# A change to a kernel

A Trainium2 kernel in raw Bass. Each change is traced through the code before it is run; then its result is given, and at the end why.

## The inputs

The reference program's inputs, by name, type and shape:

~~~text
x: float32 [6250, 128]
src: int32 [206250]
dst: int32 [206250]
edge_weight: float32 [206250]
L0_gnn_W: float32 [128, 128]
L0_gnn_W_gate: float32 [128, 1]
L0_gnn_b_gate: float32 [1]
L1_gnn_W: float32 [128, 128]
L1_gnn_b: float32 [128]
L2_gnn_W_msg: float32 [256, 128]
L2_gnn_b_msg: float32 [128]
L2_gnn_W_upd: float32 [256, 128]
L2_gnn_b_upd: float32 [128]
L3_gnn_hyperedge_weight: float32 [6250]
L3_gnn_W: float32 [128, 128]
L3_gnn_b: float32 [128]
L3_gnn_gamma: float32 [128]
L3_gnn_beta: float32 [128]
~~~

## The kernel

This version passes the check below. Parts that the changes do not touch are left out, as marked.

~~~python
from contextlib import ExitStack
import concourse.bass as bass
import numpy as np
from concourse import mybir
from concourse.bass import IndirectOffsetOnAxis
F32, I32, BF16, F16 = mybir.dt.float32, mybir.dt.int32, mybir.dt.bfloat16, mybir.dt.float16
ALU = mybir.AluOpType
ACT = mybir.ActivationFunctionType
AX = mybir.AxisListType
P = 128
NODES, EDGES = 6250, 206250
TILES = -(-NODES // P)
LAST = NODES - (TILES - 1) * P
WD = 2
WCOLS = WD * TILES
GROUPS = 25
WINDOWS = GROUPS * P
HOT = 8
TILE_HOTS = P // WD // HOT
HALF = HOT // 2
# ... lines 21 to 35 stand in the diff
W_UP, H_UP = 256.0, 64.0
W_MAX, W0_MAX = 2.0, 4.0
SET = 7
# ... lines 39 to 43 left out
def row(t, j):
    if isinstance(j, int):
        return t[:, j]
    return t[:, bass.ds(j, 1)].rearrange("p a f -> p (a f)")
# ... lines 48 to 51 left out
def on(j, lag=0):
    return not isinstance(j, int) or 0 <= j - lag < TILES
def later(j, n):
    return not isinstance(j, int) or j >= n
# ... lines 56 to 59 left out
def tiles_loop(eng, body, lag):
    peel = SLOTS + 1
    for j in range(peel):
        body(j, 0, j)
    with eng.Fori(0, (TILES - peel) // SLOTS) as k:
        for u in range(SLOTS):
# ... lines 66 to 71 stand in the diff
    return (b, c, u - 2) if u >= 2 else (1 - b, c - 1, u + HALVES - 2)
class Chain:
    def __init__(self, eng, sem, start=0):
        self.eng, self.sem, self.start, self.n = eng, sem, start, 0
    def __call__(self, ins):
# ... lines 77 to 82 stand in the diff
        sems = {}
        def s(name):
            if name not in sems:
                sems[name] = ctx.enter_context(nc.semaphore(name))
            return sems[name]
        place = [16512]
        def at(name, shape, dt, offset):
            size = int(np.prod(shape[1:])) * ESIZE[dt]
            return nc.alloc_sbuf_tensor_at(name, shape, dt, offset=offset), offset + -(-size // 32) * 32
        def keep(name, shape, dt):
            t, place[0] = at(name, shape, dt, place[0])
            return t
# ... lines 95 to 101 stand in the diff
        ident = keep("ident", [P, P], F32)
        minus16 = keep("minus16", [P, P], F16)
        w0g = keep("w0g", [P, P + 1], F32)
        w1t = keep("w1t", [P, P], F32)
        w3s = keep("w3s", [P, P], F32)
        w_h = keep("w_h", [P, 2, P], F32)
        w_s = keep("w_s", [P, P], F32)
        b1s = keep("b1s", [P, P], F32)
        bus = keep("bus", [P, P], F32)
        bmu = keep("bmu", [P, P], F32)
        cols = keep("cols", [P, 8], F32)
        stats = keep("stats", [P, TILES, 6], F32)
        mv = keep("mv", [P, TILES, 2], F32)
        rstd = keep("rstd", [P, TILES], F32)
        nmr = keep("nmr", [P, TILES], F32)
# ... lines 117 to 119 left out
        hyp = keep("hyp", [P, TILES], F32)
        t49 = keep("t49", [P, 3, TILES], F32)
        small = keep("small", [P, SLOTS, 8], F32)
        flag = keep("flag", [P, 1], I32)
        fin = keep("fin", [P, 8], F32)
        base0 = place[0]
        meta, o = at("meta", [P, 2, WINDOWS // 2, 2], F16, base0)
        meta_w, o = at("meta_w", [P, WINDOWS // 2, WEIGHTS, 2], F16, o)
        iota_r, o = at("iota_r", [P, P, 2], F16, o)
        iota_c, o = at("iota_c", [P, TILES, WD, 2], F16, o)
        base1 = o
# ... lines 131 to 170 stand in the diff
        Hb, o = at("Hb", [P, TILES, PARTS], F16, o)
        a_pairs, _ = at("a_pairs", [P, SLOTS // 2, TILES, 2, P], F16, o)
# ... lines 173 to 178 left out
        hnew, o = at("hnew", [P, SLOTS, 2, P], F32, o)
        stat, o = at("stat", [P, SLOTS, 6], F32, o)
        mvs, o = at("mvs", [P, SLOTS, 2], F32, o)
        sds, o = at("sds", [P, SLOTS], F32, o)
        hbig, o2 = at("hbig", [P, 2, SET, P], F32, o)
        dbig, _ = at("dbig", [P, 2, SET, P], F32, o2)
# ... lines 185 to 187 left out
        rows_all, g = at("rows_all", [P, TILES, WIDE], F32, g)
# ... lines 189 to 196 left out
        dinv, g = at("dinv", [P, TILES], F32, g)
        assert g <= nc.sbuf_usable_end, g
        OT, _ = at("OT", [P, TILES, P], F32, base0)
        ps = ctx.enter_context(nc.psum_tensor("ps", [P, 8, 512], F32))
        def a_slot(ph, c, i):
            if ph == 4:
                return a_turned[:, c % SLOTS, i]
            return a_pairs[:, pair_at(ph, c) % 3, i, c % 2]
        def vec(ap):
            return ap.rearrange("(a b) -> a b", a=1)
# ... lines 207 to 216 left out
        def counts_stored(eng):
            eng.wait_ge(s("filled"), 16)
            eng.wait_ge(s("stored0"), 16 * 25)
# ... lines 220 to 233 stand in the diff
                           (cols[:, 0:1], bm.rearrange("(a b) -> a b", b=1)), (cols[:, 1:2], b3.rearrange("(a b) -> a b", b=1)),
                           (cols[:, 2:3], gamma.rearrange("(a b) -> a b", b=1)), (cols[:, 3:4], beta.rearrange("(a b) -> a b", b=1))):
                sp.dma_start(to, of).then_inc(s("weights_in"), 16)
# ... lines 237 to 255 stand in the diff
                        sp.wait_ge(s("four_done"), (j - 1) * FOURS)
                    for a, done in enumerate(("hi_done", "lo_done")):
                        part = slice(a * P, (a + 1) * P)
                        sp.wait_ge(s(done), (j + 1) * HALVES)
                        sp.dma_start(g_in[:, b, part], slab(g_dram, j)[:, part]).then_inc(s(f"g_loaded{b}"), 16)
# ... lines 261 to 296 left out
            for g in range(6):
                sp.wait_ge(s("x_out"), 8 * (g + 1))
                sp.dma_start(out[g * 8 * P:(g + 1) * 8 * P].rearrange("(i p) f -> p i f", p=P), X[:, g * 8:(g + 1) * 8, :]).then_inc(s("out_stored"), 16)
            sp.wait_ge(s("x_out"), TILES)
            sp.dma_start(out[(TILES - 1) * P:NODES], X[0:LAST, TILES - 1, :]).then_inc(s("out_stored"), 16)
            sp.wait_ge(s("out_stored"), 16 * 7)
# ... lines 303 to 337 stand in the diff
                    pool.wait_ge(s("g_table"), 16 * (ph + 1))
                    with pool.Fori(0, CHUNKS):
                        pool.wait_ge(s("g_pick"), 1)
                        pool.sem_clear(s("g_pick"))
                        g.indirect_dma_start(out=picked[:], out_offset=None, in_=h_dram,
                                             in_offset=IndirectOffsetOnAxis(ap=pick[:, 0:1], axis=0)).then_inc(s(f"g_picked{ph}"), 16)
            branch(pool, layers)
# ... lines 345 to 388 stand in the diff
                    with pe.Fori(0, TILES) as j:
                        pe.wait_ge(s("g_hot"), (c + ph * CHUNKS) * TILES + j + 1)
                        mm(ps[:, 0, 0:WIDE], one_hot[:], picked[:], start=True, stop=True).then_inc(s("g_mm"), 1)
# ... lines 392 to 490 left out
            def last_step(j, k, c):
                if on(j):
# ... lines 493 to 495 left out
                    tr(ps[:, 4 + c % 2, 0:P], hrow[:, c % SLOTS], ident[:]).then_inc(s("y_turned"), 1)
            tiles_loop(pe, last_step, 0)
# ... lines 498 to 555 stand in the diff
                v.tensor_tensor(t49[:, 0], half(1), half(4), ALU.add)
                v.tensor_tensor(t49[:, 1], half(1), half(4), ALU.subtract)
# ... lines 558 to 563 left out
                v.scalar_tensor_tensor(nmr[:], t49[:, 0], -0.5, rstd[:], ALU.mult, ALU.mult).then_inc(s("normed"), 1)
            dve.wait_ge(s("x_in"), 32)
# ... lines 566 to 607 stand in the diff
                c(v.tensor_scalar(t49[:, 1], indeg[:], 0.0, None, ALU.is_gt))
                c(v.reciprocal(t49[:, 2], t49[:, 0]))
                c(v.tensor_tensor(binv[:], t49[:, 2], t49[:, 1], ALU.mult))
            def general_sum(ph):
                to, of = (0, 1) if ph in (0, 4) else (1, 0)
# ... lines 613 to 631 left out
            def layers(general):
# ... lines 633 to 660 left out
                if general:
# ... lines 662 to 668 stand in the diff
                else:
                    dve.wait_ge(s("g_parts"), SET)
# ... lines 671 to 691 left out
                def next_rows(ph, j, c):
                    at_ = lambda n: (j - n, (c - n) % SLOTS)
                    part = lambda to, t, a, z: to[:, t, a:z] if isinstance(t, int) else to[:, bass.ds(t, 1), a:z].rearrange("p a f -> p (a f)")
                    col = lambda to, t: to[:, t:t + 1] if isinstance(t, int) else to[:, bass.ds(t, 1)]
# ... lines 696 to 721 stand in the diff
                        dve.wait_ge(s("stats"), ph + 1)
# ... lines 723 to 729 left out
                        else:
# ... lines 731 to 735 left out
                            c1(v.tensor_tensor(t49[:, 0], hyp[:], Hb[:, :, 2 * P], ALU.subtract))
# ... lines 737 to 743 stand in the diff
                        if ph == 3:
                            v.tensor_copy(rows_all[:, :, P], hyp[:])
                            v.tensor_tensor(rows_all[:, :, 0:P], acc[:, :, 0:P], binv[:].unsqueeze(2).to_broadcast([P, TILES, P]), ALU.mult).then_inc(s("g_rows_all"), 1)
# ... lines 747 to 753 left out
                    def step(j, k, c, ph=ph):
# ... lines 755 to 793 left out
                        if ph in (1, 2) and on(j, 2):
# ... lines 795 to 801 left out
                            else:
# ... lines 803 to 808 left out
                                last = v.tensor_tensor(row(X, t), row(X, t), bus[:], ALU.add)
                            if general:
                                last.then_inc(s(f"dve_g{ph}"), 1)
# ... lines 812 to 819 stand in the diff
                    if ph == 1 and not general:
# ... lines 821 to 823 left out
            flat = OT[:].rearrange("p i n -> p (i n)")
# ... lines 825 to 835 left out
            v.tensor_tensor(fin[:, 7:8], cols[:, 3:4], fin[:, 6:7], ALU.subtract).then_inc(s("batch"), 1)
# ... lines 837 to 842 left out
        def _(act):
            a = nc.scalar
            def std(ph):
                act.wait_ge(s("var"), ph + 1)
                a.activation(t49[:, 1], t49[:, 1], ACT.Sqrt).then_inc(s("std"), 1)
                act.wait_ge(s("normed"), ph + 1)
# ... lines 849 to 869 stand in the diff
                    a.copy(stage[:, b, 2, :, u * SET_COLS:(u + 1) * SET_COLS], of).then_inc(s("lo_done"), 1)
                def build(j, k, c):
                    b, n = c % 2, k * (SLOTS // 2) + c // 2
                    for u in range(HALVES):
# ... lines 874 to 882 left out
                        bank = 2 * unit_at(c, u)
# ... lines 884 to 905 stand in the diff
                        lo = to[:, t, P:2 * P] if isinstance(t, int) else to[:, bass.ds(t, 1), P:2 * P].rearrange("p a f -> p (a f)")
                        a.activation(lo, hnew[:, z, 1], ACT.Copy, scale=LOW).then_inc(s(f"h_ready{ph + 1}"), 1)
# ... lines 908 to 987 left out
~~~

## The check

Each version is built for the chip and then run in the instruction-level simulator with its race detector on. The run must end, and the outputs must be finite and agree with the reference within bounds. A version can fail by a data race, a semaphore race, a deadlock, NaN or inf, wrong values, a read of memory that it has not written, or a refusal by the build. The simulator fills memory that was never written with NaN and refuses most reads of bytes that still belong to an earlier tile.

## Change 1, to the kernel above

~~~diff
--- before.py
+++ after.py
@@ -21,15 +21,21 @@
 PAIRS = HOT // 2
 WEIGHTS = 2
 ALIGN = 16
-SAMPLES = 101
+SAMPLES = 102
 RUN = ALIGN * SAMPLES
 ROWS = P * SAMPLES
-PADDED = ROWS * ALIGN + P
+BLOCKS = P // ALIGN
+FILLED = EDGES // RUN
 NO_NODE = 16384
 FITS = P // ALIGN - 1
 LOW = 2048.0
 WIDE = P + 2
 CHUNKS = -(-EDGES // P)
+PADDED = CHUNKS * P
+BATCH = 4
+BATCHES = -(-GROUPS // BATCH)
+LOT_BANKS = (3, 6, 7)
+THREE = -(-TILES // 3)
 PARTS = 2 * P + 2
 EPS = 1e-5
 SLOTS = 6
@@ -66,6 +72,8 @@
             body(k * SLOTS + (peel + u), k, peel + u)
     for j in range(TILES, TILES + lag):
         body(j, 0, j)
+def batch(m):
+    return range(m * BATCH, min(m * BATCH + BATCH, GROUPS))
 def unit_at(c, u):
     return (c + u) % 3
 def before_at(b, c, u):
@@ -77,6 +85,12 @@
         self.n += 1
         ins.then_inc(self.sem, 1)
         self.eng.wait_ge(self.sem, self.start + self.n)
+    def mark(self, ins):
+        self.n += 1
+        ins.then_inc(self.sem, 1)
+        return self.start + self.n
+    def wait(self, n):
+        self.eng.wait_ge(self.sem, n)
 def gnn_kernel(nc, x, src, dst, edge_weight, w0, wg0, bg0, w1, b1, wm, bm, wu, bu, hyper, w3, b3, gamma, beta, out):
     ctx = ExitStack()
     with ctx:
@@ -95,7 +109,7 @@
         src_pad = nc.dram_tensor("src_pad", (PADDED,), I32).ap()
         dst_pad = nc.dram_tensor("dst_pad", (PADDED,), I32).ap()
         w_pad = nc.dram_tensor("w_pad", (PADDED,), I32).ap()
-        table = nc.dram_tensor("edge_table", (ROWS, 3 * P), I32).ap()
+        table = nc.dram_tensor("edge_table", (ROWS, 3 * ALIGN), I32).ap()
         by_source = nc.dram_tensor("counts_by_source", (TILES, P, (TILES + 1) * P), F16).ap()
         g_dram = nc.dram_tensor("gated_parts", (TILES, P, 2 * P), F16).ap()
         X = keep("X", [P, TILES, P], F32)
@@ -131,40 +145,45 @@
         hot_r, o = at("hot_r", [P, 2, PAIRS, P, 2], F16, o)
         hot_c, o = at("hot_c", [P, 2, PAIRS, 1 + WEIGHTS, WCOLS, 2], F16, o)
         stage, o = at("stage", [P, 2, 1 + WEIGHTS, TILES, P], F16, o)
+        wt_at = o
         wt, o = at("wt", [P, 2, WEIGHTS, TILES, P], F16, o)
         g_in, o = at("g_in", [P, 2, 2 * P], F16, o)
         assert o <= nc.sbuf_usable_end, o
         H0, o = at("H0", [P, TILES, P], F32, base1)
         assert o <= base0 + 60 * 1024
+        tab, r = at("tab", [P, SAMPLES, 3, ALIGN], I32, o)
+        hot_b, r = at("hot_b", [P, SAMPLES // 2, P, 2], BF16, r)
+        hot_g, r = at("hot_g", [P, SAMPLES // 2, GROUPS, 2], BF16, r)
+        rec, _ = at("rec", [P, GROUPS, BLOCKS, 3, ALIGN], I32, o)
+        assert _ <= r
+        hs0, r = at("hs0", [P, SLOTS, P], F32, r)
+        hts0, r = at("hts0", [P, SLOTS, P], F32, r)
+        wraw, r = at("wraw", [P, 7, P], F32, r)
+        io_b, r = at("io_b", [P, P, 2], BF16, r)
+        before, r = at("before", [P, P], F32, r)
+        ones, r = at("ones", [P, P], F32, r)
+        diff, r = at("diff", [P, P], I32, r)
+        hrows, r = at("hrows", [P, P], F32, r)
+        assert r <= wt_at, (r, wt_at)
+        G, o = at("G", [P, TILES, 2, P], F16, wt_at)
         dst_run, o = at("dst_run", [P, RUN + 1], I32, o)
-        w_run, o = at("w_run", [P, RUN], I32, o)
-        g_tmp, o = at("g_tmp", [P, SET, P], F32, o)
-        w_lim, o = at("w_lim", [P, 4], F32, o)
-        viol, o = at("viol", [P, RUN], BF16, o)
+        w_run, o = at("w_run", [P, RUN], F32, o)
+        src_run, o = at("src_run", [P, RUN], I32, o)
+        viol, _ = at("viol", [P, RUN], BF16, o)
+        ri, o = at("ri", [P, 2, BATCH, P], I32, o)
+        assert _ <= o
         smp, o = at("smp", [P, 2, SAMPLES], I32, o)
         smpf, o = at("smpf", [P, 2, SAMPLES], BF16, o)
-        G, _ = at("G", [P, TILES, 2, P], F16, o)
-        hot_b, o = at("hot_b", [P, SAMPLES, P], BF16, o)
-        assert _ <= o
-        hot_g, o = at("hot_g", [P, SAMPLES, GROUPS], BF16, o)
-        io_b, o = at("io_b", [P, P], BF16, o)
-        before, o = at("before", [P, P], F32, o)
-        ones, o = at("ones", [P, P], F32, o)
+        pre, o = at("pre", [P, 3, BATCH, P], F32, o)
+        w_lim, o = at("w_lim", [P, 4], F32, o)
         hist, o = at("hist", [P, GROUPS], F32, o)
         tot, o = at("tot", [P, 3, GROUPS], F32, o)
         bad, o = at("bad", [P, 8], F32, o)
         first, o = at("first", [P, GROUPS], I32, o)
         basei, o = at("basei", [P, GROUPS], I32, o)
         basef, o = at("basef", [P, GROUPS], F32, o)
-        diff, o = at("diff", [P, P], I32, o)
-        rec, o = at("rec", [P, GROUPS, 3 * P], I32, o)
-        ri, o = at("ri", [P, 5, 2, P], I32, o)
-        pre, o = at("pre", [P, 5, 3, P], F32, o)
+        gates, o = at("gates", [P, 3 * THREE], F32, o)
         pad_rows, o = at("pad_rows", [1, 2, PADDED - EDGES], I32, o)
-        wraw, o = at("wraw", [P, 7, P], F32, o)
-        hrows, o = at("hrows", [P, P], F32, o)
-        hs0, o = at("hs0", [P, SLOTS, P], F32, o)
-        hts0, o = at("hts0", [P, SLOTS, P], F32, o)
         assert o <= nc.sbuf_usable_end, o
         h_dram = nc.dram_tensor("gathered_rows", (TILES * P, WIDE), F32).ap()
         Ha, o = at("Ha", [P, TILES, PARTS], F16, base0)
@@ -220,14 +239,15 @@
             eng.wait_ge(s("stored1"), 16 * 24)
         @block.sync
         def _(sp):
-            for a, b in ((dst, dst_pad), (src, src_pad), (edge_weight.bitcast(I32), w_pad)):
-                sp.dma_start(b[0:EDGES].rearrange("(a b) -> a b", a=15), a.rearrange("(a b) -> a b", a=15)).then_inc(s("pad_in"), 16)
-            sp.wait_ge(s("pads"), 2)
-            for k, b in ((1, dst_pad), (0, src_pad), (0, w_pad)):
-                sp.dma_start(vec(b[EDGES:PADDED]), pad_rows[0:1, k, :]).then_inc(s("pad_in"), 16)
-            sp.dma_start(X[:, 0:TILES - 1, :], x[0:(TILES - 1) * P].rearrange("(i p) f -> p i f", p=P)).then_inc(s("x_in"), 16)
-            sp.wait_ge(s("x_zero"), 1)
-            sp.dma_start(X[0:LAST, TILES - 1, :], x[(TILES - 1) * P:NODES]).then_inc(s("x_in"), 16)
+            def run_in(to, of, over, done, nth):
+                tail = P - P // 4
+                sp.dma_start(to[0:tail, 0:RUN + over], bass.AP(of.tensor, 0, [[RUN, tail], [1, RUN + over]])).then_inc(s(done), 16)
+                sp.wait_ge(s("run_pads"), nth)
+                sp.dma_start(to[tail:FILLED, 0:RUN + over], bass.AP(of.tensor, tail * RUN, [[RUN, FILLED - tail], [1, RUN + over]])).then_inc(s(done), 16)
+                sp.dma_start(to[FILLED:FILLED + 1, 0:EDGES - FILLED * RUN], vec(of[FILLED * RUN:EDGES])).then_inc(s(done), 16)
+            run_in(dst_run, dst, 1, "dst_in", 1)
+            run_in(w_run, edge_weight, 0, "w_in", 2)
+            run_in(src_run, src, 0, "src_in", 3)
             for to, of in ((w0g[:, 0:P], w0), (w0g[:, P:P + 1], wg0), (w3s[:], w3), (w_h[:, 0], wu[0:P]),
                            (wraw[:, 0], w1), (wraw[:, 1], wm[0:P]), (wraw[:, 2], wm[P:2 * P]), (wraw[:, 3], wu[P:2 * P]),
                            (b1s[:], spread(b1, P)), (bus[:], spread(bu, P)), (cols[:, 4:5], spread(bg0, 1)),
@@ -237,19 +257,25 @@
             sp.wait_ge(s("x_zero"), 2)
             sp.dma_start(hrows[0:TILES - 1, :], hyper[0:(TILES - 1) * P].rearrange("(i p) -> i p", p=P)).then_inc(s("weights_in"), 16)
             sp.dma_start(hrows[TILES - 1:TILES, 0:LAST], vec(hyper[(TILES - 1) * P:NODES])).then_inc(s("weights_in"), 16)
-            sp.wait_ge(s("pad_in"), 96)
-            sp.dma_start(dst_run[:], bass.AP(dst_pad.tensor, 0, [[RUN, P], [1, RUN + 1]])).then_inc(s("dst_in"), 16)
-            sp.dma_start(w_run[:], bass.AP(w_pad.tensor, 0, [[RUN, P], [1, RUN]])).then_inc(s("w_in"), 16)
-            for k, b in enumerate((src_pad, dst_pad, w_pad)):
-                sp.dma_start(table[:, k * P:(k + 1) * P], bass.AP(b.tensor, 0, [[ALIGN, ROWS], [1, P]])).then_inc(s("table_in"), 16)
+            sp.wait_ge(s("tab_keys"), 1)
+            sp.wait_ge(s("tab_src"), 1)
+            sp.dma_start(table.rearrange("(p n) a -> p (n a)", p=P), tab[:].rearrange("p n a b -> p (n a b)")).then_inc(s("table_in"), 16)
+            for c in range(SET):
+                sp.wait_ge(s("g_parts"), c + 1)
+                tiles = slice(c * SET, (c + 1) * SET)
+                sp.dma_start(g_dram[tiles].rearrange("i p n -> p i n"), G[:, tiles].rearrange("p i a f -> p i (a f)")).then_inc(s("g_stored"), 16)
             def layers(general):
                 if general:
+                    for a, b in ((dst, dst_pad), (src, src_pad), (edge_weight.bitcast(I32), w_pad)):
+                        sp.dma_start(b[0:EDGES].rearrange("(a b) -> a b", a=15), a.rearrange("(a b) -> a b", a=15)).then_inc(s("pad_in"), 16)
+                    sp.wait_ge(s("pads"), 2)
+                    for a, b in ((1, dst_pad), (0, src_pad), (0, w_pad)):
+                        sp.dma_start(vec(b[EDGES:PADDED]), pad_rows[0:1, a, :]).then_inc(s("pad_in"), 16)
+                    sp.wait_ge(s("pad_in"), 96)
                     for ph in range(5):
                         general_sum(ph)
                     return
-                sp.wait_ge(s("g_parts"), SET)
-                sp.dma_start(g_dram.rearrange("i p n -> p i n"), G[:].rearrange("p i a f -> p i (a f)")).then_inc(s("g_stored"), 16)
-                sp.wait_ge(s("g_stored"), 16)
+                sp.wait_ge(s("g_stored"), 16 * SET)
                 def hand_on(j, k, c):
                     b = c % 2
                     if later(j, 2):
@@ -303,35 +329,29 @@
         @block.gpsimd
         def _(pool):
             g = nc.gpsimd
-            g.memset(pad_rows[0:1, 0, :], 0).then_inc(s("pads"), 1)
-            g.memset(pad_rows[0:1, 1, :], NO_NODE).then_inc(s("pads"), 1)
+            g.iota(io_b[:], pattern=[[1, P], [0, 2]], base=0, channel_multiplier=0, allow_small_or_imprecise_dtypes=True).then_inc(s("iotas"), 1)
+            g.iota(diff[:], pattern=[[1, P]], base=0, channel_multiplier=-1).then_inc(s("iotas"), 1)
+            g.iota(basei[:], pattern=[[-TILES * WD * P, GROUPS]], base=0, channel_multiplier=-TILES * WD).then_inc(s("iotas"), 1)
             g.memset(X[:, TILES - 1, :], 0.0).then_inc(s("x_zero"), 1)
             g.memset(hrows[:], 0.0).then_inc(s("x_zero"), 1)
             g.memset(cols[:, 5:6], EPS).then_inc(s("eps"), 1)
-            g.iota(diff[:], pattern=[[1, P]], base=0, channel_multiplier=-1).then_inc(s("iotas"), 1)
-            g.iota(basei[:], pattern=[[-TILES * WD * P, GROUPS]], base=0, channel_multiplier=-TILES * WD).then_inc(s("iotas"), 1)
-            g.iota(io_b[:], pattern=[[1, P]], base=0, channel_multiplier=0, allow_small_or_imprecise_dtypes=True).then_inc(s("iotas"), 1)
+            g.memset(pad_rows[0:1, 0, :], 0).then_inc(s("pads"), 1)
+            g.memset(pad_rows[0:1, 1, :], NO_NODE).then_inc(s("pads"), 1)
             g.iota(iota_r[:], pattern=[[1, P], [0, 2]], base=0, channel_multiplier=0, allow_small_or_imprecise_dtypes=True).then_inc(s("iotas"), 1)
             g.iota(iota_c[:], pattern=[[1, TILES], [TILES, WD], [0, 2]], base=0, channel_multiplier=0, allow_small_or_imprecise_dtypes=True).then_inc(s("iotas"), 1)
             pool.wait_ge(s("first_ready"), 1)
-            pool.wait_ge(s("table_in"), 48)
+            pool.wait_ge(s("table_in"), 16)
             for n in range(GROUPS):
-                g.indirect_dma_start(out=rec[:, n, :], out_offset=None, in_=table,
-                                     in_offset=IndirectOffsetOnAxis(ap=first[:, n:n + 1], axis=0)).then_inc(s("rec_in"), 16)
-            pool.wait_ge(s("h0_done"), TILES)
-            pool.wait_ge(s("hist_ps"), 1)
+                g.indirect_dma_start(out=rec[:, n].rearrange("p k a b -> p (k a b)"), out_offset=None, in_=table,
+                                     in_offset=IndirectOffsetOnAxis(ap=first[:, n:n + 1], axis=0)).then_inc(s(f"rec_in{n // BATCH}"), 16)
             for c in range(SET):
-                if c:
-                    pool.wait_ge(s("g_parts"), c)
-                g.tensor_scalar(g_tmp[:], H0[:, c * SET:(c + 1) * SET], H_UP, None, ALU.mult).then_inc(s("g_scaled"), 1)
-                pool.wait_ge(s("g_scaled"), c + 1)
-                g.tensor_copy(G[:, c * SET:(c + 1) * SET, 0], g_tmp[:]).then_inc(s("g_high"), 1)
-                pool.wait_ge(s("g_high"), c + 1)
-                g.tensor_tensor(G[:, c * SET:(c + 1) * SET, 1], g_tmp[:], G[:, c * SET:(c + 1) * SET, 0], ALU.subtract).then_inc(s("g_parts"), 1)
+                pool.wait_ge(s("h0_done"), (c + 1) * SET)
+                g.tensor_copy(G[:, c * SET:(c + 1) * SET, 0], H0[:, c * SET:(c + 1) * SET]).then_inc(s("g_high"), 1)
             def layers(general):
                 if not general:
                     return
-                pool.wait_ge(s("meta"), GROUPS // 5)
+                pool.wait_ge(s("meta_keys"), BATCHES)
+                pool.wait_ge(s("meta_w"), BATCHES)
                 g.iota(gio[:], pattern=[[1, P]], base=0, channel_multiplier=0, allow_small_or_imprecise_dtypes=True)
                 g.iota(shift[:], pattern=[[-P, TILES]], base=0, channel_multiplier=0, allow_small_or_imprecise_dtypes=True).then_inc(s("g_iotas"), 1)
                 for ph in range(5):
@@ -345,44 +365,49 @@
         @block.tensor
         def _(pe):
             mm, tr = nc.tensor.matmul, nc.tensor.transpose
+            pe.wait_ge(s("hot_samples"), 1)
+            for f in range(SAMPLES):
+                last = mm(ps[:, 2, 0:GROUPS], hot_b[:, f // 2, :, f % 2], hot_g[:, f // 2, :, f % 2], start=f == 0, stop=f == SAMPLES - 1)
+            last.then_inc(s("hist_ps"), 1)
             pe.wait_ge(s("weights_in"), 16 * 17)
             pe.wait_ge(s("consts"), 1)
             tr(ps[:, 0, 0:P], wraw[:, 0], ident[:])
             tr(ps[:, 0, P:2 * P], wraw[:, 1], ident[:])
             tr(ps[:, 0, 3 * P:4 * P], hrows[:], ident[:])
             tr(ps[:, 0, 2 * P:3 * P], wraw[:, 2], ident[:]).then_inc(s("w_ps"), 1)
+            pe.wait_ge(s("hist"), 1)
+            mm(ps[:, 3, 0:GROUPS], before[:], hist[:], start=True, stop=True)
+            mm(ps[:, 3, 32:32 + GROUPS], ones[:], hist[:], start=True, stop=True).then_inc(s("hist_ps"), 1)
             pe.wait_ge(s("w_t"), 1)
             mm(ps[:, 1, 0:P], wraw[:, 4], wraw[:, 3], start=True, stop=True)
             mm(ps[:, 1, P:2 * P], wraw[:, 5], wraw[:, 3], start=True, stop=True)
             mm(ps[:, 1, 2 * P:3 * P], wraw[:, 6], wraw[:, 3], start=True, stop=True).then_inc(s("w_ps"), 1)
-            pe.wait_ge(s("hot_samples"), 1)
-            for f in range(SAMPLES):
-                last = mm(ps[:, 2, 0:GROUPS], hot_b[:, f, :], hot_g[:, f, :], start=f == 0, stop=f == SAMPLES - 1)
-            last.then_inc(s("hist_ps"), 1)
-            pe.wait_ge(s("hist"), 1)
-            mm(ps[:, 3, 0:GROUPS], before[:], hist[:], start=True, stop=True)
-            mm(ps[:, 3, 32:32 + GROUPS], ones[:], hist[:], start=True, stop=True).then_inc(s("hist_ps"), 1)
-            pe.wait_ge(s("bad"), 1)
-            mm(ps[:, 3, 64:65], ones[:], bad[:, 7:8], start=True, stop=True).then_inc(s("bad_ps"), 1)
-            def first_step(j, k, c):
-                if on(j):
+            for j in range(TILES + 1):
+                if j < TILES:
                     pe.wait_ge(s("h0_row"), j + 1)
-                    if later(j, 2):
+                    if j >= 2:
                         pe.wait_ge(s("h0_copied"), j - 1)
-                    tr(ps[:, 4 + c % 2, 0:P], hs0[:, c % SLOTS], ident[:]).then_inc(s("h0_turned"), 1)
-                if on(j, 1):
-                    t, d = j - 1, c - 1
+                    tr(ps[:, 4 + j % 2, 0:P], hs0[:, j % SLOTS], ident[:]).then_inc(s("h0_turned"), 1)
+                if j >= 1:
+                    t, lot = j - 1, (j - 1) // 3
                     pe.wait_ge(s("h0_copied"), t + 1)
-                    if later(t, 2):
-                        pe.wait_ge(s("h0_done"), t - 1)
-                    mm(ps[:, 6 + d % 2, 0:P + 1], hts0[:, d % SLOTS], w0g[:], start=True, stop=True).then_inc(s("h0_mm"), 1)
-            tiles_loop(pe, first_step, 1)
-            with pe.Fori(0, GROUPS // 5) as k:
-                for u in range(5):
-                    n = k * 5 + u
-                    pe.wait_ge(s("pre"), n + 1)
-                    for a in range(3):
-                        last = tr(ps[:, u, a * P:(a + 1) * P], pre[:, u, a], ident[:])
+                    if lot >= 3 and t % 3 == 0:
+                        pe.wait_ge(s("h0_done"), (lot - 2) * 3)
+                    mm(ps[:, LOT_BANKS[lot % 3], (t % 3) * (P + 1):(t % 3 + 1) * (P + 1)], hts0[:, t % SLOTS], w0g[:], start=True, stop=True).then_inc(s("h0_mm"), 1)
+                if j == 10:
+                    pe.wait_ge(s("bad"), 1)
+                    mm(ps[:, 0, 0:1], ones[:], bad[:, 7:8], start=True, stop=True).then_inc(s("bad_ps"), 1)
+                m, at_step = divmod(j - 9, 6)
+                if m in range(BATCHES) and at_step == 4:
+                    pe.wait_ge(s("pre"), m + 1)
+                    if m:
+                        pe.wait_ge(s("meta_keys"), m)
+                        pe.wait_ge(s("meta_w"), m)
+                    else:
+                        pe.wait_ge(s("flag"), 1)
+                    for u in range(len(batch(m))):
+                        for a in range(3):
+                            last = tr(ps[:, a, u * P:(u + 1) * P], pre[:, a, u], ident[:])
                     last.then_inc(s("turned"), 1)
             def general_sum(ph):
                 with pe.Fori(0, CHUNKS) as c:
@@ -498,58 +523,30 @@
         @block.vector
         def _(dve):
             v = nc.vector
-            dve.wait_ge(s("iotas"), 5)
+            tail = P - P // 4
+            v.memset(dst_run[tail:P], NO_NODE).then_inc(s("run_pads"), 1)
+            v.memset(w_run[tail:P], 0.0).then_inc(s("run_pads"), 1)
+            v.memset(src_run[tail:P], 0).then_inc(s("run_pads"), 1)
+            dve.wait_ge(s("iotas"), 3)
             v.tensor_scalar(ident[:], diff[:], 0, None, ALU.is_equal)
             v.tensor_scalar(minus16[:], diff[:], 0, -1.0, ALU.is_equal, ALU.mult)
             v.tensor_scalar(before[:], diff[:], 0, None, ALU.is_gt)
             v.tensor_copy(basef[:], basei[:])
             v.memset(ones[:], 1.0).then_inc(s("consts"), 1)
             dve.wait_ge(s("consts"), 1)
-            dve.wait_ge(s("weights_in"), 16 * 17)
-            v.tensor_scalar(wraw[:, 6], ones[:], cols[:, 0:1], None, ALU.mult)
-            dve.wait_ge(s("w_ps"), 1)
-            v.tensor_copy(w1t[:], ps[:, 0, 0:P])
-            v.tensor_copy(hyp[:], ps[:, 0, 3 * P:3 * P + TILES])
-            v.tensor_copy(wraw[:, 4:6].rearrange("p a f -> p (a f)"), ps[:, 0, P:3 * P]).then_inc(s("w_t"), 1)
-            dve.wait_ge(s("w_ps"), 2)
-            v.tensor_copy(w_s[:], ps[:, 1, 0:P])
-            v.tensor_copy(w_h[:, 1], ps[:, 1, P:2 * P])
-            v.tensor_copy(bmu[:], ps[:, 1, 2 * P:3 * P])
             ch = Chain(dve, s("dve"))
-            dve.wait_ge(s("dst_in"), 16)
-            v.tensor_tensor(viol[:], dst_run[:, 0:RUN], dst_run[:, 1:RUN + 1], ALU.is_gt)
+            dve.wait_ge(s("dst_in"), 48)
             runs = dst_run[:, 0:RUN].rearrange("p (n a) -> p n a", a=ALIGN)[:, :, 0]
             v.tensor_scalar(smp[:, 0], runs, 1, P - 1, ALU.logical_shift_right, ALU.bitwise_and)
             ch(v.tensor_scalar(smp[:, 1], runs, 8, None, ALU.logical_shift_right))
             ch(v.tensor_copy(smpf[:], smp[:]))
-            v.tensor_tensor(hot_g[:], io_b[:, 0:GROUPS].unsqueeze(1).to_broadcast([P, SAMPLES, GROUPS]),
-                            smpf[:, 1].unsqueeze(2).to_broadcast([P, SAMPLES, GROUPS]), ALU.is_equal)
-            v.tensor_tensor(hot_b[:], io_b[:].unsqueeze(1).to_broadcast([P, SAMPLES, P]),
-                            smpf[:, 0].unsqueeze(2).to_broadcast([P, SAMPLES, P]), ALU.is_equal).then_inc(s("hot_samples"), 1)
-            v.tensor_reduce(bad[:, 0:1], viol[:], AX.X, ALU.max)
-            dve.wait_ge(s("w_in"), 16)
-            v.tensor_reduce(w_lim[:, 0:1], w_run[:].bitcast(F32), AX.X, ALU.max)
-            v.tensor_reduce(w_lim[:, 1:2], w_run[:].bitcast(F32), AX.X, ALU.min)
-            v.tensor_reduce(w_lim[:, 2:3], w0g[:, 0:P], AX.X, ALU.max)
-            ch(v.tensor_reduce(w_lim[:, 3:4], w0g[:, 0:P], AX.X, ALU.min))
-            v.tensor_scalar(bad[:, 2:3], w_lim[:, 0:1], W_MAX, None, ALU.is_gt)
-            v.tensor_scalar(bad[:, 3:4], w_lim[:, 1:2], -W_MAX, None, ALU.is_lt)
-            v.tensor_scalar(bad[:, 4:5], w_lim[:, 2:3], W0_MAX, None, ALU.is_gt)
-            v.tensor_scalar(bad[:, 5:6], w_lim[:, 3:4], -W0_MAX, None, ALU.is_lt)
-            dve.wait_ge(s("hist_ps"), 1)
-            v.tensor_copy(hist[:], ps[:, 2, 0:GROUPS]).then_inc(s("hist"), 1)
-            dve.wait_ge(s("hist_ps"), 2)
-            dve.wait_ge(s("hist"), 1)
-            v.tensor_reduce(bad[:, 6:7], hist[:], AX.X, ALU.max)
-            ch(v.tensor_copy(tot[:, 0], ps[:, 3, 32:32 + GROUPS]))
-            ch(v.tensor_tensor_scan(tot[:, 1], ones[:, 0:GROUPS], tot[:, 0], 0.0, ALU.mult, ALU.add))
-            ch(v.tensor_tensor(tot[:, 2], tot[:, 1], tot[:, 0], ALU.subtract))
-            ch(v.tensor_tensor(tot[:, 1], tot[:, 2], ps[:, 3, 0:GROUPS], ALU.add))
-            v.tensor_scalar(first[:], tot[:, 1], -1.0, 0.0, ALU.add, ALU.max).then_inc(s("first_ready"), 1)
-            ch(v.tensor_scalar(bad[:, 1:2], bad[:, 6:7], float(FITS), None, ALU.is_gt))
-            v.tensor_reduce(bad[:, 7:8], bad[:, 0:6], AX.X, ALU.add).then_inc(s("bad"), 1)
-            dve.wait_ge(s("bad_ps"), 1)
-            v.tensor_copy(flag[:], ps[:, 3, 64:65]).then_inc(s("flag"), 1)
+            sample = lambda a, n: smpf[:, a].rearrange("p (f b) -> p f b", b=2).unsqueeze(2).to_broadcast([P, SAMPLES // 2, n, 2])
+            v.tensor_tensor(hot_g[:], io_b[:, 0:GROUPS].unsqueeze(1).to_broadcast([P, SAMPLES // 2, GROUPS, 2]), sample(1, GROUPS), ALU.is_equal)
+            v.tensor_tensor(hot_b[:], io_b[:].unsqueeze(1).to_broadcast([P, SAMPLES // 2, P, 2]), sample(0, P), ALU.is_equal).then_inc(s("hot_samples"), 1)
+            blocks = lambda t: t.rearrange("p (n b) -> p n b", b=ALIGN)
+            v.tensor_copy(tab[:, :, 1], blocks(dst_run[:, 0:RUN]))
+            dve.wait_ge(s("w_in"), 48)
+            v.tensor_copy(tab[:, :, 2].bitcast(F32), blocks(w_run[:])).then_inc(s("tab_keys"), 1)
             def norm(ph):
                 c = Chain(dve, s("norm"), ph * 3)
                 half = lambda a: stats[:, :, a]
@@ -566,42 +563,106 @@
             for j in range(TILES):
                 last = v.bn_stats(stats[:, j], X[:, j])
             last.then_inc(s("stats"), 1)
+            dve.wait_ge(s("hist_ps"), 1)
+            v.tensor_copy(hist[:], ps[:, 2, 0:GROUPS]).then_inc(s("hist"), 1)
+            dve.wait_ge(s("weights_in"), 16 * 17)
+            v.tensor_scalar(wraw[:, 6], ones[:], cols[:, 0:1], None, ALU.mult)
+            dve.wait_ge(s("w_ps"), 1)
+            v.tensor_copy(w1t[:], ps[:, 0, 0:P])
+            v.tensor_copy(hyp[:], ps[:, 0, 3 * P:3 * P + TILES])
+            v.tensor_copy(wraw[:, 4:6].rearrange("p a f -> p (a f)"), ps[:, 0, P:3 * P]).then_inc(s("w_t"), 1)
+            dve.wait_ge(s("hist_ps"), 2)
+            v.tensor_reduce(w_lim[:, 2:3], w0g[:, 0:P], AX.X, ALU.max)
+            ch(v.tensor_copy(tot[:, 0], ps[:, 3, 32:32 + GROUPS]))
+            v.tensor_reduce(w_lim[:, 3:4], w0g[:, 0:P], AX.X, ALU.min)
+            ch(v.tensor_tensor_scan(tot[:, 1], ones[:, 0:GROUPS], tot[:, 0], 0.0, ALU.mult, ALU.add))
+            ch(v.tensor_tensor(tot[:, 2], tot[:, 1], tot[:, 0], ALU.subtract))
+            ch(v.tensor_tensor(tot[:, 1], tot[:, 2], ps[:, 3, 0:GROUPS], ALU.add))
+            v.tensor_scalar(first[:], tot[:, 1], -1.0, 0.0, ALU.add, ALU.max).then_inc(s("first_ready"), 1)
             dve.wait_ge(s("stats"), 1)
             norm(0)
-            def first_step(j, k, c):
-                if on(j):
+            v.tensor_scalar(w0g[:, 0:P], w0g[:, 0:P], H_UP, None, ALU.mult)
+            dve.wait_ge(s("w_ps"), 2)
+            v.tensor_copy(w_s[:], ps[:, 1, 0:P])
+            v.tensor_copy(w_h[:, 1], ps[:, 1, P:2 * P])
+            v.tensor_copy(bmu[:], ps[:, 1, 2 * P:3 * P])
+            done = {}
+            def limits(j):
+                if j == 1:
+                    done["viol"] = ch.mark(v.tensor_tensor(viol[:], dst_run[:, 0:RUN], dst_run[:, 1:RUN + 1], ALU.is_gt))
+                if j == 2:
+                    v.tensor_reduce(w_lim[:, 0:1], w_run[:], AX.X, ALU.max)
+                if j == 3:
+                    v.tensor_reduce(w_lim[:, 1:2], w_run[:], AX.X, ALU.min)
+                    done["limits"] = ch.mark(v.tensor_reduce(bad[:, 6:7], hist[:], AX.X, ALU.max))
+                if j == 4:
+                    ch.wait(done["viol"])
+                    v.tensor_reduce(bad[:, 0:1], viol[:], AX.X, ALU.max)
+                if j == 5:
+                    ch.wait(done["limits"])
+                    v.tensor_scalar(bad[:, 1:2], bad[:, 6:7], float(FITS), None, ALU.is_gt)
+                    v.tensor_scalar(bad[:, 2:3], w_lim[:, 0:1], W_MAX, None, ALU.is_gt)
+                    v.tensor_scalar(bad[:, 3:4], w_lim[:, 1:2], -W_MAX, None, ALU.is_lt)
+                    v.tensor_scalar(bad[:, 4:5], w_lim[:, 2:3], W0_MAX, None, ALU.is_gt)
+                    done["tests"] = ch.mark(v.tensor_scalar(bad[:, 5:6], w_lim[:, 3:4], -W0_MAX, None, ALU.is_lt))
+                if j == 7:
+                    ch.wait(done["tests"])
+                    v.tensor_reduce(bad[:, 7:8], bad[:, 0:6], AX.X, ALU.add).then_inc(s("bad"), 1)
+                if j == 12:
+                    dve.wait_ge(s("bad_ps"), 1)
+                    v.tensor_copy(flag[:], ps[:, 0, 0:1]).then_inc(s("flag"), 1)
+            def edge_keys(m, at_step):
+                lot, n = batch(m), len(batch(m))
+                field = lambda a: rec[:, lot.start:lot.stop, :, a]
+                four = lambda t: t.rearrange("p n (k b) -> p n k b", b=ALIGN)
+                if at_step == 0:
+                    dve.wait_ge(s(f"rec_in{m}"), 16 * n)
+                    v.tensor_scalar(four(ri[:, 0, 0:n]), field(0), P - 1, None, ALU.bitwise_and)
+                    done["src"] = ch.mark(v.tensor_scalar(four(ri[:, 1, 0:n]), field(0), 7, None, ALU.logical_shift_right))
+                if at_step == 1:
+                    ch.wait(done["src"])
+                    if m:
+                        dve.wait_ge(s("turned"), m)
+                    v.tensor_copy(pre[:, 0, 0:n], ri[:, 0, 0:n])
+                    done["codes"] = ch.mark(v.scalar_tensor_tensor(four(pre[:, 1, 0:n]), field(1), float(TILES), four(ri[:, 1, 0:n]), ALU.mult, ALU.add))
+                if at_step == 2:
+                    ch.wait(done["codes"])
+                    done["based"] = ch.mark(v.tensor_tensor(pre[:, 1, 0:n], pre[:, 1, 0:n], basef[:, lot.start:lot.stop].unsqueeze(2).to_broadcast([P, n, P]), ALU.add))
+                    v.tensor_copy(four(pre[:, 2, 0:n]), field(2).bitcast(F32))
+                if at_step == 3:
+                    ch.wait(done["based"])
+                    flat = pre[:, 1, 0:n].rearrange("p n e -> p (n e)")
+                    v.tensor_scalar(flat, flat, -1.0, 255.0, ALU.max, ALU.min).then_inc(s("pre"), 1)
+            def edge_weights(m, at_step):
+                lot, n = batch(m), len(batch(m))
+                pairs = slice(lot.start * P // 2, lot.stop * P // 2)
+                of = ps[:, 2, 0:n * P].rearrange("p (n b) -> p n b", b=2)
+                if at_step == 0:
+                    dve.wait_ge(s("turned"), m + 1)
+                    done["high"] = ch.mark(v.tensor_scalar(meta_w[:, pairs, 0], of, W_UP, None, ALU.mult))
+                if at_step == 1:
+                    ch.wait(done["high"])
+                    v.scalar_tensor_tensor(meta_w[:, pairs, 1], of, W_UP, meta_w[:, pairs, 0], ALU.mult, ALU.subtract).then_inc(s("meta_w"), 1)
+            for j in range(TILES + SET + 3):
+                if j < TILES:
                     dve.wait_ge(s("h0_turned"), j + 1)
-                    if later(j, SLOTS):
+                    if j >= SLOTS:
                         dve.wait_ge(s("h0_mm"), j - (SLOTS - 1))
-                    v.tensor_copy(hts0[:, c % SLOTS], ps[:, 4 + c % 2, 0:P]).then_inc(s("h0_copied"), 1)
-            tiles_loop(dve, first_step, 0)
-            dve.wait_ge(s("rec_in"), 16 * GROUPS)
-            dve.wait_ge(s("h0_done"), TILES)
-            with dve.Fori(0, GROUPS // 5) as k:
-                for u in range(5):
-                    n = k * 5 + u
-                    c = Chain(dve, s("dve_pre"), n * 3)
-                    field = lambda a: rec[:, bass.ds(n, 1), a * P:(a + 1) * P].rearrange("p a f -> p (a f)")
-                    v.tensor_scalar(ri[:, u, 0], field(0), P - 1, None, ALU.bitwise_and)
-                    c(v.tensor_scalar(ri[:, u, 1], field(0), 7, None, ALU.logical_shift_right))
-                    v.tensor_copy(pre[:, u, 0], ri[:, u, 0])
-                    v.tensor_copy(pre[:, u, 2], field(2).bitcast(F32))
-                    c(v.scalar_tensor_tensor(pre[:, u, 1], field(1), float(TILES), ri[:, u, 1], ALU.mult, ALU.add))
-                    c(v.tensor_scalar(pre[:, u, 1], pre[:, u, 1], basef[:, bass.ds(n, 1)], -1.0, ALU.add, ALU.max))
-                    v.tensor_scalar(pre[:, u, 1], pre[:, u, 1], 255.0, None, ALU.min).then_inc(s("pre"), 1)
-                for u in range(5):
-                    n = k * 5 + u
-                    c = Chain(dve, s("dve_meta"), n)
-                    pairs = bass.ds(n * (P // 2), P // 2)
-                    flat = lambda ap: ap.rearrange("p (n b) -> p n b", b=2)
-                    part = lambda a: meta[:, a, pairs] if a < 2 else meta_w[:, pairs, a - 2]
-                    dve.wait_ge(s("turned"), n + 1)
-                    v.tensor_copy(part(0), flat(ps[:, u, 0:P]))
-                    v.tensor_copy(part(1), flat(ps[:, u, P:2 * P]))
-                    c(v.tensor_scalar(part(2), flat(ps[:, u, 2 * P:3 * P]), W_UP, None, ALU.mult))
-                    last = v.scalar_tensor_tensor(part(3), flat(ps[:, u, 2 * P:3 * P]), W_UP, part(2), ALU.mult, ALU.subtract)
-                last.then_inc(s("meta"), 1)
-            dve.wait_ge(s("meta"), GROUPS // 5)
+                    v.tensor_copy(hts0[:, j % SLOTS], ps[:, 4 + j % 2, 0:P]).then_inc(s("h0_copied"), 1)
+                limits(j)
+                m, at_step = divmod(j - 9, 6)
+                if m in range(BATCHES):
+                    edge_keys(m, at_step)
+                m, at_step = divmod(j - 15, 6)
+                if m in range(BATCHES):
+                    edge_weights(m, at_step)
+                c, at_lot = divmod(j - (SET + 8), SET)
+                if c in range(SET) and at_lot == 0:
+                    dve.wait_ge(s("g_high"), c + 1)
+                    v.tensor_tensor(G[:, c * SET:(c + 1) * SET, 1], H0[:, c * SET:(c + 1) * SET], G[:, c * SET:(c + 1) * SET, 0], ALU.subtract).then_inc(s("g_parts"), 1)
+            dve.wait_ge(s("meta_keys"), BATCHES)
+            dve.wait_ge(s("meta_w"), BATCHES)
+            dve.wait_ge(s("iotas"), 5)
             def degrees(c):
                 c(v.tensor_copy(indeg[:], extra[:, :, 0]))
                 v.tensor_scalar(t49[:, 0], indeg[:], 1.0, None, ALU.max)
@@ -662,7 +723,7 @@
                     dve.wait_ge(s("g_iotas"), 1)
                     v.memset(rows_all[:], 0.0).then_inc(s("g_zero"), 1)
                     dve.wait_ge(s("g_zero"), 1)
-                    v.tensor_copy(rows_all[:, :, 0:P], H0[:]).then_inc(s("g_rows_all"), 1)
+                    v.tensor_scalar(rows_all[:, :, 0:P], H0[:], 1.0 / H_UP, None, ALU.mult).then_inc(s("g_rows_all"), 1)
                     general_sum(0)
                     v.tensor_tensor(X[:], X[:], acc[:, :, 0:P], ALU.add).then_inc(s("g_x"), 1)
                     dve.wait_ge(s("g_x"), 1)
@@ -696,26 +757,27 @@
                     to = Hb if ph == 1 else Ha
                     if on(j, 5):
                         t, z = at_(5)
-                        dve.wait_ge(s(f"new_row{ph}"), t + 1)
-                        v.tensor_scalar(part(to, t, 0, P), hnew[:, z, 0], 1.0, None, ALU.mult).then_inc(s(f"new_high{ph}"), 1)
+                        dve.wait_ge(s("new_row"), t + 1 + (ph - 1) * TILES)
+                        v.tensor_scalar(part(to, t, 0, P), hnew[:, z, 0], 1.0, None, ALU.mult).then_inc(s("new_high"), 1)
                     if on(j, 2):
                         t, z = at_(2)
-                        v.bn_stats(stat[:, z], row(X, t)).then_inc(s(f"row_stats{ph}"), 1)
-                        dve.wait_ge(s(f"row_stats{ph}"), t + 1)
+                        v.bn_stats(stat[:, z], row(X, t)).then_inc(s("row_stats"), 1)
+                        dve.wait_ge(s("row_stats"), t + 1 + (ph - 1) * TILES)
                     if on(j, 4):
-                        dve.wait_ge(s(f"row_std{ph}"), j - 3)
+                        dve.wait_ge(s("row_std"), j - 3 + (ph - 1) * TILES)
                     if on(j, 5):
                         t, z = at_(5)
-                        dve.wait_ge(s(f"new_high{ph}"), t + 1)
-                        v.tensor_tensor(hnew[:, z, 1], hnew[:, z, 0], part(to, t, 0, P), ALU.subtract).then_inc(s(f"new_rest{ph}"), 1)
+                        dve.wait_ge(s("new_high"), t + 1 + (ph - 1) * TILES)
+                        v.tensor_tensor(hnew[:, z, 1], hnew[:, z, 0], part(to, t, 0, P), ALU.subtract).then_inc(s("new_rest"), 1)
                     if on(j, 2):
                         t, z = at_(2)
-                        v.bn_aggr(mvs[:, z], stat[:, z]).then_inc(s(f"row_var{ph}"), 1)
+                        v.bn_aggr(mvs[:, z], stat[:, z]).then_inc(s("row_var"), 1)
                     if on(j, 4):
                         t, z = at_(4)
-                        v.reciprocal(col(rstd, t), sds[:, z:z + 1]).then_inc(s(f"row_inv{ph}"), 1)
-                        dve.wait_ge(s(f"row_inv{ph}"), t + 1)
-                        v.scalar_tensor_tensor(col(nmr, t), mvs[:, z, 0:1], -1.0, col(rstd, t), ALU.mult, ALU.mult).then_inc(s(f"row_norm{ph}"), 1)
+                        v.reciprocal(col(rstd, t), sds[:, z:z + 1]).then_inc(s("row_inv"), 1)
+                        dve.wait_ge(s("row_inv"), t + 1 + (ph - 1) * TILES)
+                        v.scalar_tensor_tensor(col(nmr, t), mvs[:, z, 0:1], -1.0, col(rstd, t), ALU.mult, ALU.mult).then_inc(s("row_norm"), 1)
+                e = Chain(dve, s("g_after")) if general else None
                 for ph in (1, 2, 3, 4):
                     if ph == 1 or (general and ph < 4):
                         v.memset(t49[:], 0.0).then_inc(s("stats"), 1)
@@ -737,7 +799,6 @@
                             c1(v.tensor_scalar(Hb[:, :, 2 * P + 1], t49[:, 0], LOW, None, ALU.mult))
                     if general:
                         general_sum(ph)
-                        e = Chain(dve, s(f"g_after{ph}"))
                         e(v.tensor_copy(extra[:], acc[:, :, P:WIDE]))
                         if ph == 1:
                             degrees(e)
@@ -812,8 +873,8 @@
                                 dve.wait_ge(s(f"dve_g{ph}"), t + 1)
                                 v.bn_stats(row(stats, t), row(X, t))
                             else:
-                                last.then_inc(s(f"x_new{ph}"), 1)
-                                dve.wait_ge(s(f"x_new{ph}"), t + 1)
+                                last.then_inc(s("x_new"), 1)
+                                dve.wait_ge(s("x_new"), t + 1 + (ph - 1) * TILES)
                         if ph in (1, 2) and not general:
                             next_rows(ph, j, c)
                     tiles_loop(dve, step, 2 if general or ph > 2 else 5)
@@ -849,21 +910,37 @@
             def relu_row(to, j):
                 col = lambda t: t[:, j:j + 1] if isinstance(j, int) else t[:, bass.ds(j, 1)]
                 return a.activation(to, row(X, j), ACT.Relu, bias=col(nmr), scale=col(rstd))
+            act.dma_start(X[:, 0:TILES - 1, :], x[0:(TILES - 1) * P].rearrange("(i p) f -> p i f", p=P)).then_inc(s("x_in"), 16)
+            act.wait_ge(s("x_zero"), 1)
+            act.dma_start(X[0:LAST, TILES - 1, :], x[(TILES - 1) * P:NODES]).then_inc(s("x_in"), 16)
+            act.wait_ge(s("src_in"), 48)
+            a.copy(tab[:, :, 0], src_run[:].rearrange("p (n b) -> p n b", b=ALIGN)).then_inc(s("tab_src"), 1)
             std(0)
             act.wait_ge(s("eps"), 1)
-            def first_step(j, k, c):
-                if on(j):
-                    if later(j, SLOTS):
+            for j in range(TILES + 6):
+                if j < TILES:
+                    if j >= SLOTS:
                         act.wait_ge(s("h0_turned"), j - (SLOTS - 1))
-                    relu_row(hs0[:, c % SLOTS], j).then_inc(s("h0_row"), 1)
-                if on(j, 2):
-                    t, d = j - 2, c - 2
-                    act.wait_ge(s("h0_mm"), t + 1)
-                    o = ps[:, 6 + d % 2, :]
-                    a.activation(small[:, d % SLOTS, 0:1], o[:, P:P + 1], ACT.Sigmoid, bias=cols[:, 4:5]).then_inc(s("gated"), 1)
-                    act.wait_ge(s("gated"), t + 1)
-                    a.activation(row(H0, t), o[:, 0:P], ACT.Copy, scale=small[:, d % SLOTS, 0:1]).then_inc(s("h0_done"), 1)
-            tiles_loop(act, first_step, 2)
+                    relu_row(hs0[:, j % SLOTS], j).then_inc(s("h0_row"), 1)
+                if j >= 6:
+                    t, lot = j - 6, (j - 6) // 3
+                    if t % 3 == 0:
+                        act.wait_ge(s("gated"), lot + 1)
+                    o = ps[:, LOT_BANKS[lot % 3], (t % 3) * (P + 1):(t % 3 + 1) * (P + 1)]
+                    a.activation(H0[:, t], o[:, 0:P], ACT.Copy, scale=gates[:, t:t + 1]).then_inc(s("h0_done"), 1)
+                lot, part = divmod(j - 5, 3)
+                if lot in range(THREE) and part == 0:
+                    n = min(3, TILES - 3 * lot)
+                    act.wait_ge(s("h0_mm"), 3 * lot + n)
+                    o = ps[:, LOT_BANKS[lot % 3], 0:n * (P + 1)].rearrange("p (t f) -> p t f", t=n)
+                    a.activation(gates[:, 3 * lot:3 * lot + n], o[:, :, P], ACT.Sigmoid, bias=cols[:, 4:5]).then_inc(s("gated"), 1)
+                m, at_step = divmod(j - 15, 6)
+                if m in range(BATCHES) and at_step == 0:
+                    act.wait_ge(s("turned"), m + 1)
+                    span = slice(batch(m).start * P, batch(m).stop * P)
+                    flat = lambda n: meta[:, n].rearrange("p n b -> p (n b)")[:, span]
+                    a.copy(flat(0), ps[:, 0, 0:span.stop - span.start])
+                    a.copy(flat(1), ps[:, 1, 0:span.stop - span.start]).then_inc(s("meta_keys"), 1)
             def layers(general):
                 def low_parts(b, c, u):
                     of = ps[:, 2 * unit_at(c, u) + 1, 0:HALF * WCOLS].rearrange("p (i x) -> p i x", i=TILES)
@@ -884,22 +961,21 @@
                         of = ps[:, bank:bank + 2, 0:HALF * WCOLS].rearrange("p k (i x) -> p k i x", i=TILES)
                         a.copy(stage[:, b, 0:2, :, u * SET_COLS:(u + 1) * SET_COLS], of).then_inc(s("hi_done"), 1)
                 if not general:
-                    act.wait_ge(s("g_stored"), 16)
                     tiles_loop(act, build, 0)
                     for u in (HALVES - 2, HALVES - 1):
                         act.wait_ge(s("low_left"), (TILES - 1) * HALVES + u + 1)
                         low_parts(0, TILES - 1, u)
                 def next_rows(ph, j, c):
                     if on(j, 5):
-                        act.wait_ge(s(f"new_rest{ph}"), j - 4)
+                        act.wait_ge(s("new_rest"), j - 4 + (ph - 1) * TILES)
                     if on(j, 4):
-                        act.wait_ge(s(f"row_norm{ph}"), j - 3)
+                        act.wait_ge(s("row_norm"), j - 3 + (ph - 1) * TILES)
                     if on(j, 3):
                         z = (c - 3) % SLOTS
-                        act.wait_ge(s(f"row_var{ph}"), j - 2)
-                        a.activation(sds[:, z:z + 1], mvs[:, z, 1:2], ACT.Sqrt, bias=cols[:, 5:6]).then_inc(s(f"row_std{ph}"), 1)
+                        act.wait_ge(s("row_var"), j - 2 + (ph - 1) * TILES)
+                        a.activation(sds[:, z:z + 1], mvs[:, z, 1:2], ACT.Sqrt, bias=cols[:, 5:6]).then_inc(s("row_std"), 1)
                     if on(j, 4):
-                        relu_row(hnew[:, (c - 4) % SLOTS, 0], j - 4).then_inc(s(f"new_row{ph}"), 1)
+                        relu_row(hnew[:, (c - 4) % SLOTS, 0], j - 4).then_inc(s("new_row"), 1)
                     if on(j, 5):
                         t, z = j - 5, (c - 5) % SLOTS
                         to = Hb if ph == 1 else Ha
~~~

### Trace

1. Hunks in order.
 - Constants: SAMPLES 102, RUN 1632, FILLED, PADDED, BATCH, LOT_BANKS (3, 6, 7).
 - `Chain`: gains `mark` and `wait`.
 - `table`: rows of 48.
 - SBUF map: `tab`, `rec`, `G`, `dst_run`, `ri`, `pre`, `gates` are placed anew.
 - SP: run loads, the table store, seven G stores, and padding only in the general path.
 - Pool: iota order, 384-wide gathers from 48-wide rows, G high parts.
 - PE: histogram first; an unrolled loop on banks 4/5, lots on 3/6/7, edge transposes on 0/1/2.
 - DVE: same loop, spread limits, keys and weights.
 - General path: 1/H_UP.
 - Phase semaphores merged; one `g_after` chain.
 - ACT: X loads, source copy, lots, keys, and the `g_stored` wait removed.

2. Edge runs. 206250 // 1632 = 126, remainder 618. The first load ends at 95·1632+1633 = 156673. The second covers rows 96 to 125 and ends at 205633, below 206250. Row 126 gets 618 values. The memsets fill partitions 96 to 127 first, and `sp.wait_ge(s("run_pads"), nth)` orders them before the second and third loads. The first load touches other partitions. Readers wait for 48, the full count of three DMAs. Row 127 is covered by the memset, which precedes those loads. Closed.

3. Space. Sizes from `base1`: H0 25088, tab 19584, hot_b 26112, hot_g 5120, then hs0 3072, hts0 3072, wraw 3584 and five buffers of 512, which gives 88192. `wt_at` is 4096+9408+75264 = 88768, so the assertion holds. From `wt_at`: G 25088, dst_run 6560, w_run 6528, src_run 6528, ri 4096, smp 832, smpf 416, pre 6144, w_lim 32, hist 128, tot 320, bad 32, first, basei and basef 384, gates 224, pad_rows 704, in all 58016. The end is `base1`+146784. The old chain ended at `base1`+146960 (its pad_rows took 5808, hot_b 25856, rec 38400). The new one is smaller. viol needs 3264 within ri's 4096. Closed.

4. Does `rec` overwrite live bytes? Its 38400 bytes cover tab and part of hot_b. Pool waits `table_in` 16, so tab has been read. `first_ready` comes from DVE after `hist_ps` 2, so PE has finished with hot_b. Closed.

5. Gather range. Real samples number 12891, so `first` is at most 12890, and eight blocks end at row 12897, below 13056. Rows are `p*102+n`, matching the table store. Eight rows of 48 give [8, 3, 16], which is the layout of `rec[:, n]`. The output holds 384 elements per index while `in_` has rows of 48. If the index is scaled by the row of `in_` and the length comes from `out`, the result is right. The Trainium skill does not say how the builder takes the length. This stays open.

6. Histogram. `sample` gives [P,51,n,2] and `hot_b[:, f // 2, :, f % 2]` picks sample f. The Pool iotas io_b, diff, basei come first, so `iotas` 3 covers them. `hist` is read again by DVE at j=3: DVE passed `hist_ps` 2, which PE sends after `pe.wait_ge(s("hist"), 1)`. That closes the read after write across the removed wait.

7. Start-up order. PE sends `w_ps` 1, waits `hist`, sends `hist_ps` 2, waits `w_t`, sends `w_ps` 2. DVE writes hist, takes `w_ps` 1, sends `w_t`, takes `hist_ps` 2, then `w_ps` 2. There is no cycle. The in-place scaling of w0g has no increment of its own, but PE's first product waits `h0_copied`, a later DVE instruction, and DVE's queue is strict FIFO; its limit reads come earlier, and the `ch` waits after them cover them. Column P stays unscaled for the gate.

8. Loop on PE, DVE, ACT. First trips: ACT j=5 waits `h0_mm` 3 (PE j=3), then tile 0 at j=6 waits `gated` 1. Banks: lot 3 reuses bank 3 after `h0_done` 3, all of lot 0; in general 3(L−2) covers lot L−3. Lot 0's bank 3 was read by DVE for `tot` before `h0_copied` 1. Width 387 fits 512. hs0 and hts0 slots: waits of j−5 match six slots. Last: lot 16 is gated at ACT j=53 with `h0_mm` 49, and tile 48 follows at j=54, inside 55 trips.

9. Limits. The flag: PE j=10 waits `bad` (DVE j=7) and writes bank 0; DVE j=12 reads it; PE's batch 0 waits `flag`. `viol` is reduced at j=4 and ri written at j=9, behind DVE's own wait for "tests" at j=7, whose mark at j=5 comes after that reduce. The marks for "viol", "limits" and "tests" follow the instructions they stand for. Closed.

10. Batches. DVE j=9..12 makes `pre` 1; PE j=13 turns it; ACT and DVE read at j=15; PE j=19 waits `meta_keys` 1 and `meta_w` 1. Last: m=6, PE j=49 (range ends at 49), DVE j=51 and 52, ACT j=51. `turned` m protects pre before step 1 of batch m. ACT reads banks 0 and 1, DVE reads bank 2, and neither shares a bank with the lots. Codes are clamped to −1..255, exact in fp16.

11. G. DVE j=15+7c waits `g_high` c+1, hence `h0_done` 7c+7, at ACT j=7c+12. That needs at most PE j=7c+10, and DVE trips before 15+7c. For c=0 ACT has not yet reached its first `turned` wait. No cycle. The last is j=57, inside 59 trips. H0 already carries H_UP through w0g, so the product matches, and the general path divides it out.

12. Removed ACT wait on `g_stored`. Old G, starting near `base1`+46144, lay in `stage`; new G starts at `wt_at`, past `stage`. H0 under `stage` is last read by Pool and DVE, and DVE waits `g_high` 7. SP waits `16 * SET` before its layer work, which loads g_in and probably wt; the lines that write wt are left out. In the general path nothing printed waits for `g_stored`, and the placement of the general buffers is left out, so an overlap with G cannot be shown.

13. Merged semaphores. In phase 2 every shown wait adds 49, and phase 1 supplies 49 increments of each `new_*` and `row_*` name. `x_new` adds (ph−1)·49 with one increment per tile and phase, as far as printed. The `g_after` chain keeps counting on one object. Padding: 1612·128 = 206336, leaving 86 per row, and `pad_in` 96 counts six DMAs.

14. Weighing. No printed line gives a certain fault. The riskiest new access is the reuse of lot banks by PE against ACT, closed by `pe.wait_ge(s("h0_done"), (lot - 2) * 3)`. The remaining doubts are the 384-wide gather from 48-wide rows and the unseen placement of general buffers beside G's unwaited store. The forecast is a pass.

Verdict before the run: it passes the check (chance of passing: 68 in 100).

### Result

The version passed the check. It also gave the right result on a Trainium2 chip.

## Why change 1 passed

A near version failed with a data race:

~~~text
PsumBankConflict: PSUM bank conflict (core 0): DVE READ(ps) and the earlier PE WRITE(ps) both use PSUM bank 4, partitions 0-31, and nothing orders them: the earlier instruction is PE instruction #113 and engine DVE is only synchronized with PE instructions through #112.
Prior Instruction I-1070 :  PE Matmult wait:S[h0_row]>=2 out=[dt.float32@ps_set+2176:[[4096, 128], [1, 128]]] in=[dt.float32@ident_50_set:[[128, 128], [1, 128]], dt.float32@hs0_87_set+128:[[768, 128], [1, 128]]] start_tensor_calc=True stop_tensor_calc=True is_transpose=True tile_size=(128, 128) tile_position=(0, 0)  update:S[h0_turned]++1
[cut]
~~~

From that version to this one (the hunks that bear on the fault; 8 others are left out):

~~~diff
--- before.py
+++ after.py
@@ -384,7 +386,7 @@
                 if j < TILES:
                     pe.wait_ge(s("h0_row"), j + 1)
-                    if j >= 4:
-                        pe.wait_ge(s("h0_copied"), j - 3)
-                    tr(ps[:, 4, (j % 4) * P:(j % 4 + 1) * P], hs0[:, j % SLOTS], ident[:]).then_inc(s("h0_turned"), 1)
+                    if j >= 2:
+                        pe.wait_ge(s("h0_copied"), j - 1)
+                    tr(ps[:, 4 + j % 2, 0:P], hs0[:, j % SLOTS], ident[:]).then_inc(s("h0_turned"), 1)
                 if j >= 1:
                     t, lot = j - 1, (j - 1) // 3
@@ -643,15 +649,18 @@
                     if j >= SLOTS:
                         dve.wait_ge(s("h0_mm"), j - (SLOTS - 1))
-                    v.tensor_copy(hts0[:, j % SLOTS], ps[:, 4, (j % 4) * P:(j % 4 + 1) * P]).then_inc(s("h0_copied"), 1)
+                    v.tensor_copy(hts0[:, j % SLOTS], ps[:, 4 + j % 2, 0:P]).then_inc(s("h0_copied"), 1)
                 limits(j)
-                m, at_step = divmod(j - 10, 8)
-                if m in range(GROUPS // BATCH):
+                m, at_step = divmod(j - 9, 6)
+                if m in range(BATCHES):
                     edge_keys(m, at_step)
+                m, at_step = divmod(j - 15, 6)
+                if m in range(BATCHES):
+                    edge_weights(m, at_step)
                 c, at_lot = divmod(j - (SET + 8), SET)
                 if c in range(SET) and at_lot == 0:
                     dve.wait_ge(s("g_high"), c + 1)
                     v.tensor_tensor(G[:, c * SET:(c + 1) * SET, 1], H0[:, c * SET:(c + 1) * SET], G[:, c * SET:(c + 1) * SET, 0], ALU.subtract).then_inc(s("g_parts"), 1)
-            dve.wait_ge(s("meta_keys"), GROUPS // BATCH)
-            dve.wait_ge(s("meta_w"), GROUPS // BATCH)
+            dve.wait_ge(s("meta_keys"), BATCHES)
+            dve.wait_ge(s("meta_w"), BATCHES)
             dve.wait_ge(s("iotas"), 5)
             def degrees(c):
~~~

The rule comes from the message and the PSUM page: two engines on one bank and one group of 32 partitions must be ordered, even at different columns. The page says such overlap raises an error on the chip.

The place most easily broken is PE's transpose of tile j+1 while DVE copies tile j. This version writes `ps[:, 4 + j % 2, 0:P]`, so neighbouring tiles use banks 4 and 5. Bank 4 or 5 is reused two tiles later, behind `pe.wait_ge(s("h0_copied"), j - 1)`, which covers tile j−2. DVE's `h0_turned` wait of j+1 orders each copy after its own transpose.

The near version packed four tiles into bank 4 at `(j % 4) * P` and waited `h0_copied` j−3 only from j = 4. Its message shows a PE write at `ps_set+2176`, which is 4·512+128, after `h0_row` 2: tile 1. It orders DVE with PE only through #112, and the write is #113. The DVE read is likely tile 0's copy; its instruction is cut from the text. The columns were disjoint, but the bank was shared.

The trace in hindsight. The forecast was right. Step 8 carried the loop, yet for reuse it tested only the lot banks and the hs0 and hts0 slots. It never tested banks 4 and 5 against `h0_copied`, where the near version failed, and step 14 named the lot banks as the riskiest reuse.

Step 3 is false at "`base1`+146960" and "pad_rows took 5808": 5808 bytes round up to 5824, and the old end is `base1`+146976. The new end of 146784 stays smaller.

The pass settles step 5's doubt about gathering 384 elements from 48-wide rows. Step 12 rested on a guess about `wt` and on left-out general buffers; whether the runs entered the general path is not shown.

To carry over. When a change repacks PE outputs that another engine drains, check each PE write against the reads still open on the same bank and partitions, not the same columns, and count which tile the wait releases.
